# Causal masking of the attention scores: row maxima on the Vector engine, and the range of head pairs masked after the probabilities

A Trainium2 kernel in raw Bass, reviewed for correctness before it was run.

## The reference

~~~python
import numpy as np
import jax
import jax.numpy as jnp
def _softmax(x, axis=-1):
    return jax.nn.softmax(x, axis=axis)
def _gelu(x):
    return jax.nn.gelu(x, approximate=True)
def _silu(x):
    return jax.nn.silu(x)
def _sigmoid(x):
    return jax.nn.sigmoid(x)
def _layernorm(x, axis=-1, eps=1e-05):
    m = jnp.mean(x, axis=axis, keepdims=True)
    v = jnp.var(x, axis=axis, keepdims=True)
    return (x - m) / jnp.sqrt(v + eps)
def _scatter_add(tgt, idx, src, axis=0):
    return tgt.at[idx].add(src)
def _segment_sum(src, seg, n):
    return jax.ops.segment_sum(src, seg, n)
kernel_name = 'mk_prb_d2_jaxref_r4_fd5a7d'
def setup_inputs(seed: int=0):
    np.random.seed(seed)
    _w = jnp.asarray
    def _L0_attn_setup():
        import jax, jax.numpy as jnp
        import numpy as np
        B, T, D = (2, 512, 256)
        H = 16
        HD = D // H
        DL = 128
        NR = 64
        EPS = 1.1920929e-07
        def _rms_norm(x, w):
            ms = jnp.mean(jnp.square(x), axis=-1, keepdims=True)
            return x * jax.lax.rsqrt(ms + EPS) * w
        key = jax.random.key(seed)
        ks = jax.random.split(key, 10)
        s = 0.02
        return {'x': jax.random.normal(ks[0], (B, T, D), dtype=jnp.float32), 'W_DQ': jax.random.normal(ks[1], (DL, HD), dtype=jnp.float32) * s, 'W_UQ': jax.random.normal(ks[2], (HD, DL), dtype=jnp.float32) * s, 'W_DKV': jax.random.normal(ks[3], (2 * DL, HD), dtype=jnp.float32) * s, 'W_UKV': jax.random.normal(ks[4], (2 * HD, 2 * DL), dtype=jnp.float32) * s, 'W_QR': jax.random.normal(ks[5], (NR, HD), dtype=jnp.float32) * s, 'W_KR': jax.random.normal(ks[6], (NR, HD), dtype=jnp.float32) * s, 'W_O': jax.random.normal(ks[7], (HD, HD), dtype=jnp.float32) * s, 'q_norm_w': jnp.ones((HD,), dtype=jnp.float32), 'k_norm_w': jnp.ones((HD,), dtype=jnp.float32)}
    _L0_attn_in = _L0_attn_setup()
    def _L0_ffn_setup():
        import jax, jax.numpy as jnp
        import numpy as np
        SWIGLU_ALPHA = 1.702
        SWIGLU_LIMIT = 7.0
        TOP_K = 4
        key = jax.random.key(seed)
        k = jax.random.split(key, 5)
        B, S, D, E, I = (2, 256, 256, 8, 512)
        return {'hidden_states': jax.random.normal(k[0], (B, S, D), dtype=jnp.float32), 'router_weight': jax.random.normal(k[1], (E, D), dtype=jnp.float32) * 0.02, 'router_bias': jnp.zeros((E,), dtype=jnp.float32), 'gate_up_proj': jax.random.normal(k[2], (E, 2 * I, D), dtype=jnp.float32) * 0.02, 'gate_up_proj_bias': jnp.zeros((E, 2 * I), dtype=jnp.float32), 'down_proj': jax.random.normal(k[3], (E, D, I), dtype=jnp.float32) * 0.02, 'down_proj_bias': jnp.zeros((E, D), dtype=jnp.float32)}
    _L0_ffn_in = _L0_ffn_setup()
    def _L1_attn_setup():
        import jax, jax.numpy as jnp
        import numpy as np
        B, L, D, H = (2, 512, 256, 16)
        HD = D // H
        NEG = -1000000000.0
        def sparsemax(z):
            n = z.shape[-1]
            z_sorted = jnp.flip(jnp.sort(z, axis=-1), axis=-1)
            cssv = jnp.cumsum(z_sorted, axis=-1)
            r = jnp.arange(1, n + 1, dtype=z.dtype)
            support = 1.0 + r * z_sorted > cssv
            k = jnp.sum(support, axis=-1, keepdims=True)
            cssv_k = jnp.take_along_axis(cssv, k - 1, axis=-1)
            tau = (cssv_k - 1.0) / k.astype(z.dtype)
            return jnp.maximum(z - tau, 0.0)
        key = jax.random.key(seed)
        ks = jax.random.split(key, 5)
        s = 1.0 / np.sqrt(D)
        return {'x': jax.random.normal(ks[0], (B, L, D), dtype=jnp.float32), 'Wq': jax.random.normal(ks[1], (D, D), dtype=jnp.float32) * s, 'Wk': jax.random.normal(ks[2], (D, D), dtype=jnp.float32) * s, 'Wv': jax.random.normal(ks[3], (D, D), dtype=jnp.float32) * s, 'Wo': jax.random.normal(ks[4], (D, D), dtype=jnp.float32) * s}
    _L1_attn_in = _L1_attn_setup()
    def _L1_ffn_setup():
        import jax, jax.numpy as jnp
        import numpy as np
        B, S, D = (2, 512, 256)
        H, HKV = (16, 4)
        HD = D // H
        F, E, K = (512, 8, 2)
        THETA = 10000.0
        EPS = 1e-05
        def _rmsnorm(x, w):
            return x * jax.lax.rsqrt(jnp.mean(x * x, axis=-1, keepdims=True) + EPS) * w
        def _rope_cos_sin(seq_len, head_dim, theta):
            inv_freq = 1.0 / theta ** (jnp.arange(0, head_dim, 2, dtype=jnp.float32) / head_dim)
            freqs = jnp.arange(seq_len, dtype=jnp.float32)[:, None] * inv_freq
            return (jnp.cos(freqs), jnp.sin(freqs))
        def _apply_rope(x, cos, sin):
            x1, x2 = jnp.split(x, 2, axis=-1)
            c = cos[None, :, None, :]
            s = sin[None, :, None, :]
            return jnp.concatenate([x1 * c - x2 * s, x2 * c + x1 * s], axis=-1)
        key = jax.random.key(seed)
        ks = jax.random.split(key, 12)
        s = 0.02
        return {'hidden_states': jax.random.normal(ks[0], (B, S, D), jnp.float32), 'ln1_w': 1.0 + 0.1 * jax.random.normal(ks[1], (D,), jnp.float32), 'ln2_w': 1.0 + 0.1 * jax.random.normal(ks[2], (D,), jnp.float32), 'Wq': s * jax.random.normal(ks[3], (D, H * HD), jnp.float32), 'Wk': s * jax.random.normal(ks[4], (D, HKV * HD), jnp.float32), 'Wv': s * jax.random.normal(ks[5], (D, HKV * HD), jnp.float32), 'Wo': s * jax.random.normal(ks[6], (H * HD, D), jnp.float32), 'Wr': s * jax.random.normal(ks[7], (D, E), jnp.float32), 'Wg': s * jax.random.normal(ks[8], (E, D, F), jnp.float32), 'Wu': s * jax.random.normal(ks[9], (E, D, F), jnp.float32), 'Wd': s * jax.random.normal(ks[10], (E, F, D), jnp.float32)}
    _L1_ffn_in = _L1_ffn_setup()
    _d = {'L0_attn_x': _L0_attn_in['x'], 'L0_attn_W_DQ': _L0_attn_in['W_DQ'], 'L0_attn_W_UQ': _L0_attn_in['W_UQ'], 'L0_attn_W_DKV': _L0_attn_in['W_DKV'], 'L0_attn_W_UKV': _L0_attn_in['W_UKV'], 'L0_attn_W_QR': _L0_attn_in['W_QR'], 'L0_attn_W_KR': _L0_attn_in['W_KR'], 'L0_attn_W_O': _L0_attn_in['W_O'], 'L0_attn_q_norm_w': _L0_attn_in['q_norm_w'], 'L0_attn_k_norm_w': _L0_attn_in['k_norm_w'], 'L0_ffn_router_weight': _L0_ffn_in['router_weight'], 'L0_ffn_router_bias': _L0_ffn_in['router_bias'], 'L0_ffn_gate_up_proj': _L0_ffn_in['gate_up_proj'], 'L0_ffn_gate_up_proj_bias': _L0_ffn_in['gate_up_proj_bias'], 'L0_ffn_down_proj': _L0_ffn_in['down_proj'], 'L0_ffn_down_proj_bias': _L0_ffn_in['down_proj_bias'], 'L1_attn_Wq': _L1_attn_in['Wq'], 'L1_attn_Wk': _L1_attn_in['Wk'], 'L1_attn_Wv': _L1_attn_in['Wv'], 'L1_attn_Wo': _L1_attn_in['Wo'], 'L1_ffn_ln1_w': _L1_ffn_in['ln1_w'], 'L1_ffn_ln2_w': _L1_ffn_in['ln2_w'], 'L1_ffn_Wq': _L1_ffn_in['Wq'], 'L1_ffn_Wk': _L1_ffn_in['Wk'], 'L1_ffn_Wv': _L1_ffn_in['Wv'], 'L1_ffn_Wo': _L1_ffn_in['Wo'], 'L1_ffn_Wr': _L1_ffn_in['Wr'], 'L1_ffn_Wg': _L1_ffn_in['Wg'], 'L1_ffn_Wu': _L1_ffn_in['Wu'], 'L1_ffn_Wd': _L1_ffn_in['Wd']}
    _x0 = _d['L0_attn_x']
    _d['L0_attn_x'] = jax.random.normal(jax.random.fold_in(jax.random.key(seed), 1), (8, 512, 256), dtype=_x0.dtype)
    del _x0
    return _d
def reference(L0_attn_x, L0_attn_W_DQ, L0_attn_W_UQ, L0_attn_W_DKV, L0_attn_W_UKV, L0_attn_W_QR, L0_attn_W_KR, L0_attn_W_O, L0_attn_q_norm_w, L0_attn_k_norm_w, L0_ffn_router_weight, L0_ffn_router_bias, L0_ffn_gate_up_proj, L0_ffn_gate_up_proj_bias, L0_ffn_down_proj, L0_ffn_down_proj_bias, L1_attn_Wq, L1_attn_Wk, L1_attn_Wv, L1_attn_Wo, L1_ffn_ln1_w, L1_ffn_ln2_w, L1_ffn_Wq, L1_ffn_Wk, L1_ffn_Wv, L1_ffn_Wo, L1_ffn_Wr, L1_ffn_Wg, L1_ffn_Wu, L1_ffn_Wd):
    def _L0_attn_ref(x, W_DQ, W_UQ, W_DKV, W_UKV, W_QR, W_KR, W_O, q_norm_w, k_norm_w):
        import jax, jax.numpy as jnp
        import numpy as np
        B, T, D = (2, 512, 256)
        H = 16
        HD = D // H
        DL = 128
        NR = 64
        EPS = 1.1920929e-07
        def _rms_norm(x, w):
            ms = jnp.mean(jnp.square(x), axis=-1, keepdims=True)
            return x * jax.lax.rsqrt(ms + EPS) * w
        b, t, d = x.shape
        scale = HD ** (-0.5)
        xh = x.reshape(b, t, H, HD).transpose(0, 2, 1, 3)
        c_q = jnp.einsum('bhtd,ld->bhtl', xh, W_DQ)
        q_c = jnp.einsum('bhtl,dl->bhtd', c_q, W_UQ)
        q_c_norm = _rms_norm(q_c, q_norm_w)
        q_r = jnp.einsum('bhtd,rd->bhtr', q_c_norm, W_QR)
        q = jnp.concatenate([q_c_norm, q_r], axis=-1)
        c_kv = jnp.einsum('bhtd,ld->bhtl', xh, W_DKV)
        kv = jnp.einsum('bhtl,dl->bhtd', c_kv, W_UKV)
        k_c, v_c = (kv[..., :HD], kv[..., HD:])
        k_c_norm = _rms_norm(k_c, k_norm_w)
        k_r = jnp.einsum('bhtd,rd->bhtr', xh, W_KR)
        k = jnp.concatenate([k_c_norm, k_r], axis=-1)
        scores = jnp.einsum('bhqd,bhkd->bhqk', q, k) * scale
        causal = jnp.triu(jnp.full((t, t), -jnp.inf, dtype=scores.dtype), k=1)
        attn = jax.nn.softmax(scores + causal, axis=-1)
        ctx = jnp.einsum('bhqk,bhkd->bhqd', attn, v_c)
        out = jnp.einsum('bhtd,od->bhto', ctx, W_O)
        return out.transpose(0, 2, 1, 3).reshape(b, t, d)
    def _L0_ffn_ref(hidden_states, router_weight, router_bias, gate_up_proj, gate_up_proj_bias, down_proj, down_proj_bias):
        import jax, jax.numpy as jnp
        import numpy as np
        SWIGLU_ALPHA = 1.702
        SWIGLU_LIMIT = 7.0
        TOP_K = 4
        B, S, D = hidden_states.shape
        E = router_weight.shape[0]
        x = hidden_states.reshape(-1, D)
        N = x.shape[0]
        logits = x @ router_weight.T + router_bias
        topk_logits, topk_idx = jax.lax.top_k(logits, TOP_K)
        topk_w = jax.nn.softmax(topk_logits.astype(jnp.float32), axis=-1)
        combine = jnp.zeros((N, E), dtype=jnp.float32)
        combine = combine.at[jnp.arange(N)[:, None], topk_idx].set(topk_w)
        gate_up = jnp.einsum('nd,ejd->nej', x, gate_up_proj) + gate_up_proj_bias
        gate, up = jnp.split(gate_up, 2, axis=-1)
        gate = jnp.minimum(gate, SWIGLU_LIMIT)
        up = jnp.clip(up, -SWIGLU_LIMIT, SWIGLU_LIMIT)
        act = (up + 1.0) * gate * jax.nn.sigmoid(SWIGLU_ALPHA * gate)
        out = jnp.einsum('nei,edi->ned', act, down_proj) + down_proj_bias
        y = jnp.einsum('ned,ne->nd', out, combine.astype(out.dtype))
        return y.reshape(B, S, D)
    def _L1_attn_ref(x, Wq, Wk, Wv, Wo):
        import jax, jax.numpy as jnp
        import numpy as np
        B, L, D, H = (2, 512, 256, 16)
        HD = D // H
        NEG = -1000000000.0
        def sparsemax(z):
            n = z.shape[-1]
            z_sorted = jnp.flip(jnp.sort(z, axis=-1), axis=-1)
            cssv = jnp.cumsum(z_sorted, axis=-1)
            r = jnp.arange(1, n + 1, dtype=z.dtype)
            support = 1.0 + r * z_sorted > cssv
            k = jnp.sum(support, axis=-1, keepdims=True)
            cssv_k = jnp.take_along_axis(cssv, k - 1, axis=-1)
            tau = (cssv_k - 1.0) / k.astype(z.dtype)
            return jnp.maximum(z - tau, 0.0)
        b, l, d = x.shape
        def proj(W):
            return jnp.einsum('bld,ed->ble', x, W).reshape(b, l, H, HD).transpose(0, 2, 1, 3)
        q, k, v = (proj(Wq), proj(Wk), proj(Wv))
        scores = jnp.einsum('bhqd,bhkd->bhqk', q, k) / np.sqrt(HD)
        causal = jnp.tril(jnp.ones((l, l), dtype=bool))
        scores = jnp.where(causal, scores, NEG)
        attn = sparsemax(scores)
        out = jnp.einsum('bhqk,bhkd->bhqd', attn, v)
        out = out.transpose(0, 2, 1, 3).reshape(b, l, d)
        return jnp.einsum('bld,ed->ble', out, Wo)
    def _L1_ffn_ref(hidden_states, ln1_w, ln2_w, Wq, Wk, Wv, Wo, Wr, Wg, Wu, Wd):
        import jax, jax.numpy as jnp
        import numpy as np
        B, S, D = (2, 512, 256)
        H, HKV = (16, 4)
        HD = D // H
        F, E, K = (512, 8, 2)
        THETA = 10000.0
        EPS = 1e-05
        def _rmsnorm(x, w):
            return x * jax.lax.rsqrt(jnp.mean(x * x, axis=-1, keepdims=True) + EPS) * w
        def _rope_cos_sin(seq_len, head_dim, theta):
            inv_freq = 1.0 / theta ** (jnp.arange(0, head_dim, 2, dtype=jnp.float32) / head_dim)
            freqs = jnp.arange(seq_len, dtype=jnp.float32)[:, None] * inv_freq
            return (jnp.cos(freqs), jnp.sin(freqs))
        def _apply_rope(x, cos, sin):
            x1, x2 = jnp.split(x, 2, axis=-1)
            c = cos[None, :, None, :]
            s = sin[None, :, None, :]
            return jnp.concatenate([x1 * c - x2 * s, x2 * c + x1 * s], axis=-1)
        b, s, d = hidden_states.shape
        residual = hidden_states
        h = _rmsnorm(hidden_states, ln1_w)
        q = (h @ Wq).reshape(b, s, H, HD)
        k = (h @ Wk).reshape(b, s, HKV, HD)
        v = (h @ Wv).reshape(b, s, HKV, HD)
        cos, sin = _rope_cos_sin(s, HD, THETA)
        q = _apply_rope(q, cos, sin)
        k = _apply_rope(k, cos, sin)
        rep = H // HKV
        k = jnp.repeat(k, rep, axis=2)
        v = jnp.repeat(v, rep, axis=2)
        scores = jnp.einsum('bqhd,bkhd->bhqk', q, k) / np.sqrt(HD).astype(np.float32)
        causal = jnp.tril(jnp.ones((s, s), dtype=bool))
        scores = jnp.where(causal[None, None], scores, jnp.finfo(scores.dtype).min)
        attn = jax.nn.softmax(scores, axis=-1)
        ctx = jnp.einsum('bhqk,bkhd->bqhd', attn, v).reshape(b, s, H * HD)
        attn_out = ctx @ Wo
        h = jnp.clip(residual + attn_out, -100.0, 100.0)
        residual = h
        hn = _rmsnorm(h, ln2_w)
        flat = hn.reshape(b * s, d)
        logits = flat @ Wr
        probs = jax.nn.softmax(logits, axis=-1)
        topv, topi = jax.lax.top_k(probs, K)
        topv = topv / jnp.sum(topv, axis=-1, keepdims=True)
        w = jnp.sum(jax.nn.one_hot(topi, E, dtype=flat.dtype) * topv[..., None], axis=1)
        g = jnp.einsum('td,edf->etf', flat, Wg)
        u = jnp.einsum('td,edf->etf', flat, Wu)
        a = jax.nn.silu(g) * u
        o = jnp.einsum('etf,efd->etd', a, Wd)
        moe_out = jnp.einsum('te,etd->td', w, o).reshape(b, s, d)
        out = jnp.clip(residual + moe_out, -100.0, 100.0)
        return out
    x = L0_attn_x
    xn = _layernorm(x, axis=-1)
    x = x + _L0_attn_ref(xn, L0_attn_W_DQ, L0_attn_W_UQ, L0_attn_W_DKV, L0_attn_W_UKV, L0_attn_W_QR, L0_attn_W_KR, L0_attn_W_O, L0_attn_q_norm_w, L0_attn_k_norm_w) + _L0_ffn_ref(xn, L0_ffn_router_weight, L0_ffn_router_bias, L0_ffn_gate_up_proj, L0_ffn_gate_up_proj_bias, L0_ffn_down_proj, L0_ffn_down_proj_bias)
    xn = _layernorm(x, axis=-1)
    x = x + _L1_attn_ref(xn, L1_attn_Wq, L1_attn_Wk, L1_attn_Wv, L1_attn_Wo) + _L1_ffn_ref(xn, L1_ffn_ln1_w, L1_ffn_ln2_w, L1_ffn_Wq, L1_ffn_Wk, L1_ffn_Wv, L1_ffn_Wo, L1_ffn_Wr, L1_ffn_Wg, L1_ffn_Wu, L1_ffn_Wd)
    return x
_drawn_inputs = setup_inputs
def setup_inputs(seed=0):
    import zlib
    import numpy as np
    out = dict(_drawn_inputs(seed))
    spreads = {'L0_attn_q_norm_w': (1.0, 0.6),
     'L0_attn_k_norm_w': (1.0, 0.6),
     'L0_ffn_router_bias': (0.0, 0.1),
     'L0_ffn_gate_up_proj_bias': (0.0, 0.404),
     'L0_ffn_down_proj_bias': (0.0, 0.1)}
    factors = {'L0_attn_W_DQ': 8.0,
     'L0_attn_W_UQ': 8.0,
     'L0_attn_W_DKV': 8.0,
     'L0_attn_W_UKV': 8.0,
     'L0_attn_W_QR': 8.0,
     'L0_attn_W_KR': 8.0,
     'L0_attn_W_O': 8.0,
     'L1_ffn_ln1_w': 8.0,
     'L1_ffn_ln2_w': 8.0,
     'L1_ffn_Wq': 8.0,
     'L1_ffn_Wk': 8.0,
     'L1_ffn_Wv': 8.0,
     'L1_ffn_Wo': 8.0,
     'L1_ffn_Wr': 7.968,
     'L1_ffn_Wg': 6.982,
     'L1_ffn_Wu': 6.92,
     'L1_ffn_Wd': 6.9,
     'L1_attn_Wq': 8.0,
     'L1_attn_Wk': 7.973,
     'L1_attn_Wv': 7.683,
     'L1_attn_Wo': 7.723}
    for name, (base, spread) in spreads.items():
        noise = np.random.default_rng([zlib.crc32(name.encode()), seed]).standard_normal(out[name].shape)
        drawn = base * np.exp(spread * noise) if base else spread * noise
        out[name] = jnp.asarray(drawn.astype(out[name].dtype))
    for name, factor in factors.items():
        out[name] = (out[name] * factor).astype(out[name].dtype)
    return out
~~~

## The kernel before

This version passed the check below.

Parts that the change does not touch are left out, as marked.

~~~python
from contextlib import ExitStack
import numpy as np
import concourse.bass as bass
from concourse import mybir
P = 128
F32 = mybir.dt.float32
F32R = mybir.dt.float32r
BF16 = mybir.dt.bfloat16
I32 = mybir.dt.int32
ALU = mybir.AluOpType
ACT = mybir.ActivationFunctionType
AX = mybir.AxisListType
RMAX = bass.bass_isa.ReduceOp.max
B, T, D = 8, 512, 256
H, HD = 16, 16
HKV = 4
E, F = 8, 512
NT = T // P
DC = D // P
FC = F // P
NP = H // 2
NTOK = B * T
CHOICES = (4, 2)
TS = 256
XR = D + E
BLOCKS = NTOK // TS + 1
PAD_BLOCKS = 16
ROWS = (E * BLOCKS + PAD_BLOCKS) * TS
GU, DN = DC * 2 * F, FC * D
GB = 2 * GU + 16
TABLE = 80
TILES = tuple(NTOK * k // TS + E - 1 for k in CHOICES)
FIRST_TILE = (0, TILES[0])
PIECES = (15, 6)
SPANS = tuple((a, a - -6 * t // n) for a, t, n in zip((21, 138), TILES, PIECES))
FIRST_GATHERS = 55
PARTS = (slice(0, 4), slice(4, 10), slice(10, H))
FIRST_SCATTERS = (10, 5, 5, 10, 10, 8, 10, 5, 5, 5, 5, 10, 12, 12, 12, 4)
KINDS = ["mla"] * B + ["gqa"] * B + ["spm"] * B
SW = 64
SHIFT = 3 * HD
MASKED = -1.0e30
LN_EPS, QK_EPS, RMS_EPS = 1e-5, 1.1920929e-07, 1e-5
ALPHA, LIMIT = 1.702, 7.0
NEWTON = 21
Q_UNITS = []
K_UNITS = []
# ... lines 48 to 50 left out
NU = len(Q_UNITS)
PT_AT = {0: 0, 2: 512, 3: 768, 1: 896}
PT_W = 1280
class Chain:
    def __init__(self, eng, sem):
        self.eng, self.sem, self.n = eng, sem, 0
    def __call__(self, ins):
        self.n += 1
        ins.then_inc(self.sem, 1)
        self.eng.wait_ge(self.sem, self.n)
class Ring:
    def __init__(self, banks, releases, last):
        self.banks, self.releases, self.last = banks, releases, last
        self.uses, self.turn = 0, 0
        self.by = {engine: 0 for engine in releases}
        self.at, self.count, self.former, self.place = {}, {}, {}, {}
    def add(self, name, engine):
# ... lines 68 to 73 left out
        self.last[bank.name] = (self.releases[engine], self.by[engine])
    def change(self, banks):
        self.banks, self.turn = banks, 0
    def bank(self, name):
# ... lines 78 to 98 left out
def build(nc, dram, outs, ctx):
    def sb(name, shape, dt=F32, stack=ctx):
        if stack is not ctx:
            name = f"{name}_{nc.next_id()}"
        return stack.enter_context(nc.sbuf_tensor(name, shape, dt))
# ... lines 104 to 106 left out
    x1_dram = nc.dram_tensor("x1_scratch", [NTOK, D], F32).ap()
    z_dram = nc.dram_tensor("z_scratch", [NTOK, D], F32).ap()
    xs_dram = nc.dram_tensor("xs_scratch", [ROWS, XR], F32).ap()
    ys_dram = nc.dram_tensor("ys_scratch", [TILES[0] * TS, D], F32).ap()
    wu_dram = [nc.dram_tensor(f"wu{i}_scratch", [E, P, GB], F32).ap() for i in range(2)]
    wd_dram = [nc.dram_tensor(f"wd{i}_scratch", [E, P, 2 * DN], F32).ap() for i in range(2)]
    xs_blocks = xs_dram.rearrange("(n t p) d -> n p t d", p=P, t=2)
    ys_blocks = ys_dram.rearrange("(n t p) d -> n p t d", p=P, t=2)
    x1_rows = x1_dram.rearrange("(b t p) d -> b p t d", p=P, t=NT)
    z_rows = z_dram.rearrange("(b t p) d -> b p t d", p=P, t=NT)
    banks = [ctx.enter_context(nc.psum_tensor(f"bank{i}", [P, 512], F32)) for i in range(8)]
    x_banks, gate_bank, up_bank, down_bank = banks[0:2], banks[2], banks[3], banks[4]
    ident = sb("ident", [P, P])
    ident_bf = sb("ident_bf", [P, P], BF16)
    masks_bf = sb("masks_bf", [P, 2, 2, P], BF16)
    tie = sb("tie", [P, E, E])
    flag = sb("flag", [P, 8])
    minus_half = sb("minus_half", [P, NT])
    flag_all = sb("flag_all", [P, 8])
    upper = sb("upper", [P, P])
    ones = sb("ones", [P, P])
    pick = sb("pick", [P, 4, E])
    first = sb("first", [P, E])
    steps = sb("steps", [P, BLOCKS])
    count = sb("count", [P, TABLE])
    running = sb("running", [P, E])
    base = sb("base", [P, NT, E])
    slots = [sb("slots0", [P, B * NT, 4], I32), sb("slots1", [P, B * NT, 2], I32)]
    table = sb("table", [P, 2, TABLE], I32)
    ends = sb("ends", [P, E], I32)
    flag_int = sb("flag_int", [P, 1], I32)
    acc = sb("acc", [P, B * NT, D])
    V = [sb(f"V{i}", [P, NT, H, HD + 1]) for i in range(2)]
    xT = sb("xT", [P, DC, T])
    stats = [sb(f"stats{i}", [P, 64]) for i in range(2)]
    rt = sb("rt", [P, 8, NT * E])
    arena = -(-nc.sbuf_base // 32) * 32
    def sem_maker():
        made = []
        def new(name):
            s = nc.alloc_semaphore(f"{name}_{nc.next_id()}")
# ... lines 148 to 153 left out
    def setup(masks, pairs, fills):
        new, done = sem_maker()
        loaded, cast, filled = new("loaded"), new("cast"), new("filled")
        pairs = [(to[tuple(slice(None) for _ in to.shape)], dram[name]) for to, name in (
            (ident, "c_ident"), (masks, "c_masks"), (tie, "c_tie"), (upper, "c_upper"), (pick, "c_pick"),
            (first, "c_first"), (running, "c_first"), (steps, "c_steps"), (count, "c_count"))] + pairs
        with nc.Block() as block:
            @block.sync
            def _(sp):
                for to, frm in pairs:
                    sp.dma_start(to, frm).then_inc(loaded, 16)
                sp.wait_ge(loaded, 16 * len(pairs))
            @block.vector
            def _(dve):
                for i in range(2):
                    dve.memset(V[i][:, :, :, HD:HD + 1], 1.0).then_inc(filled, 1)
                dve.memset(flag[:, :], 0.0).then_inc(filled, 1)
                dve.memset(minus_half[:, :], -0.5).then_inc(filled, 1)
                dve.memset(ones[:, :], 1.0).then_inc(filled, 1)
                for to, value in fills:
                    dve.memset(to, value).then_inc(filled, 1)
                dve.wait_ge(loaded, 16 * len(pairs))
                dve.tensor_copy(ident_bf[:, :], ident[:, :]).then_inc(cast, 1)
                dve.tensor_copy(masks_bf[:, :, :, :], bcast(masks[:, :, :], 2, 2)).then_inc(cast, 1)
                dve.wait_ge(cast, 2)
                dve.wait_ge(filled, 5 + len(fills))
        done()
    def fold(weights, f):
        new, done = sem_maker()
        dq, uq, dkv, ukv, kr, qr, wo, bm = (f[name] for name in ("dq", "uq", "dkv", "ukv", "kr", "qr", "wo", "bm"))
        av, four = f["av"], f["four"]
        products, copied, value = new("products"), new("copied"), new("value")
        ps, pv = banks[0], banks[1]
        with nc.Block() as block:
            @block.tensor
            def _(pe):
                pe.matmul(ps[:, 0:16], dq[:, :], uq[:, :], start=True, stop=True)
                for c in range(2):
                    pe.matmul(ps[:, 16:32], dkv[:, c, :], ukv[:, c, 0:HD], start=(c == 0), stop=(c == 1))
                pe.matmul(ps[:, 32:48], kr[:, :], qr[:, :], start=True, stop=True)
                for c in range(2):
# ... lines 195 to 264 left out
    def tabulate_on(dve, chain, scratch, empty, cleared, tabled):
# ... lines 266 to 283 left out
        chain(dve.tensor_scalar(which[:, 0, :], which[:, 0, :], float(E - 1), None, ALU.min))
        dve.tensor_copy(table[:, 0, :], which[:, 2, :]).then_inc(tabled, 1)
        dve.tensor_copy(table[:, 1, :], which[:, 0, :]).then_inc(tabled, 1)
    def compact_slots(dve, chain, layer, scratch, tabled):
        k = CHOICES[layer]
        own = slots[layer][:, 0:B * NT, :].rearrange("p n k -> p (n k)")
        n, at, beyond, move = (scratch[name] for name in ("n", "at", "beyond", "move"))
        chain(dve.tensor_copy(at[:, 0, :], own))
        chain(dve.scalar_tensor_tensor(move[:, 0, :], n[:, 2, :], float(TS), first[:, :], ALU.mult, ALU.subtract))
        chain(dve.tensor_copy(move[:, 1, :], move[:, 0, :]))
        chain(dve.tensor_tensor(move[:, 1, 1:E], move[:, 0, 1:E], move[:, 0, 0:E - 1], ALU.subtract))
        chain(dve.tensor_tensor(beyond[:, :, :], bcast(at[:, 0, :], 2, E), bcast(first[:, :], 1, B * NT * k), ALU.is_ge))
        chain(dve.tensor_tensor(beyond[:, :, :], beyond[:, :, :], bcast(move[:, 1, :], 1, B * NT * k), ALU.mult))
        chain(dve.tensor_reduce(at[:, 1, :], beyond[:, :, :], AX.X, ALU.add))
        chain(dve.tensor_tensor(at[:, 0, :], at[:, 0, :], at[:, 1, :], ALU.add))
        dve.tensor_copy(own, at[:, 0, :]).then_inc(tabled, 1)
        dve.tensor_copy(running[:, :], first[:, :]).then_inc(tabled, 1)
        dve.wait_ge(tabled, 4)
    def pipeline(kinds, its, mems, em=None, general=False):
        new, done = sem_maker()
        nb = len(kinds)
        steps = nb * NP
        start = {kind: kinds.index(kind) for kind in kinds}
        rows_at = [sum(kind != "gqa" for kind in kinds[:n + 1]) for n in range(nb)]
        def loc(n):
# ... lines 309 to 311 left out
        def key_pair(G):
            return G - G % (NP // HKV) if kinds[G // NP] == "gqa" else G
        key_pairs = sorted({key_pair(G) for G in range(steps)})
        key_at = {G: key_pairs.index(key_pair(G)) for G in range(steps)}
        plan = {}
        for layer, (a, b) in enumerate(SPANS if em else ()):
            work = []
            for s in range(FIRST_TILE[layer], FIRST_TILE[layer] + TILES[layer] + 1):
                cur, prev = s < FIRST_TILE[layer] + TILES[layer], s > FIRST_TILE[layer]
                ups = [[("gate", s, m), ("up", s, m)] if cur else [] for m in range(2)]
                downs = [[("down", s - 1, m)] if prev else [] for m in range(2)]
                if layer == 0:
                    work += ups[0] + ups[1][:1] + downs[0] + ups[1][1:] + downs[1]
                else:
                    work += ups[0] + downs[0] + ups[1] + downs[1]
            for G in range(a, b):
                own = work[PIECES[layer] * (G - a):PIECES[layer] * (G - a + 1)]
                plan[G] = [own[len(own) * q // 6:len(own) * (q + 1) // 6] for q in range(6)]
        begins, ends_at = [a for a, _ in SPANS], [b for _, b in SPANS]
        def layer_of(s):
            return int(s >= FIRST_TILE[1])
        def last_tile(s):
            return s + 1 in (FIRST_TILE[1], FIRST_TILE[1] + TILES[1])
        def tiles_to(s):
            return FIRST_TILE[layer_of(s)] + TILES[layer_of(s)]
        wide, narrow = (banks[0:4], banks[4:8]), (banks[0:2], banks[5:8])
        last = {}
        x_full, x_act, x_dve = new("x_full"), new("x_act"), new("x_dve")
        s_full, s_act, s_dve = new("s_full"), new("s_act"), new("s_dve")
        first_banks = (banks[0:2], banks[2:8]) if general else wide
        X = Ring(first_banks[0], {"act": x_act, "dve": x_dve}, last)
        S = Ring(first_banks[1], {"act": s_act, "dve": s_dve}, last)
        dve_step, pool_step, pt_ready = new("dve_step"), new("pool_step"), new("pt_ready")
        rows_in = new("rows_in")
        var_ready, std_ready, xn_ready = new("var_ready"), new("std_ready"), new("xn_ready")
# ... lines 347 to 397 left out
        with block as block:
            @block.tensor
            def _(pe):
# ... lines 401 to 417 left out
                def up(s, m, side):
# ... lines 419 to 429 left out
                    for h in range(2):
                        if h and m == 0 and side == 1 and not last_tile(s):
                            turn_x(s + 1)
                        terms = [(part, x, k) for part, x in ((0, em["xh"]), (0, em["xl"]), (GU, em["xh"]))
                                 for k in range(DC)]
                        for n, (part, x, k) in enumerate(terms):
                            col = part + 2 * F * k + first_col + P * (2 * m + h)
                            mm = pe.matmul(bank[:, TS * h:TS * (h + 1)], gu[:, col:col + P],
                                           x[s % 2][:, TS * k:TS * (k + 1)],
                                           start=(n == 0), stop=(n == len(terms) - 1))
                    mm.then_inc(full, 1)
                def down(s, half):
# ... lines 442 to 450 left out
                    for n, (a, part, j) in enumerate(terms):
                        tok = TS * (j % 2) + P * half
                        mm = pe.matmul(down_bank[:, D * half:D * (half + 1)], a[s % 2][:, j // 2, tok:tok + P],
                                       dn[:, part + D * j:part + D * (j + 1)],
                                       start=(n == 0), stop=(n == len(terms) - 1))
                    mm.then_inc(y_full, 1)
                def experts(G, q, some=slice(None)):
                    for what, s, i in plan[G][q][some]:
                        if what == "gate":
                            up(s, i, 0)
                        elif what == "up":
                            up(s, i, 1)
                        else:
                            down(s, i)
                def scores(which, G, units):
                    mem = mems[kinds[G // NP]]
                    bare = which == "k" and G in plan
                    masks_last = which == "q" and len(S.banks) == len(units)
                    side = 0 if which == "q" else 1
                    def mask(u, start):
                        unit = (Q_UNITS if which == "q" else K_UNITS)[u]
                        diag = min(first + (P * blk if which == "q" else 0) for _, blk, first, _ in unit)
                        return pe.matmul(S.bank((which, G, u))[:, diag:diag + P * len(unit)], ident_bf[:, :],
                                         masks_bf[:, side, 0:len(unit), :].rearrange("p n k -> p (n k)"),
                                         start=start, stop=not start, skip_group_check=True)
                    for u in units:
                        name = (which, G, u)
                        S.add(name, "dve" if which == "q" else "act")
                        if S.former[name]:
                            pe.wait_ge(*S.former[name])
                        bank = S.bank(name)
                        unit = (Q_UNITS if which == "q" else K_UNITS)[u]
                        if not bare and not masks_last:
                            mask(u, True)
                        for n, (j, blk, first, width) in enumerate(unit):
                            begin = n == 0 and (bare or masks_last)
                            end = n == len(unit) - 1 and not masks_last
                            ks = mem["ksT"][key_at[G] % 2][j]
                            if which == "q":
                                mm = pe.matmul(bank[:, first:first + width], mem["qsT"][:, P * blk:P * (blk + 1)],
                                               ks[:, 0:width], start=begin, stop=end, skip_group_check=True)
                            else:
                                mm = pe.matmul(bank[:, first:first + width], ks[:, P * blk:P * (blk + 1)],
                                               mem["qaT"][:, T - width:T], start=begin, stop=end, skip_group_check=True)
                        if not masks_last:
                            mm.then_inc(s_full, 1)
                    if masks_last:
                        for u in units:
                            mask(u, False).then_inc(s_full, 1)
                def turn_rows(n):
# ... lines 501 to 504 left out
                def project(n, t):
# ... lines 506 to 514 left out
                    cols = 512 if kind == "spm" else 384
                    if kind == "spm" and loc(n) == 0 and t == 0 and not general:
                        pe.wait_ge(w_in, 32)
                    bank = take(f"proj{n}.{t}a", "act")
# ... lines 519 to 530 left out
                    pe.wait_ge(stack_ready, G + 1)
                    turn_q(f"Tq{G}", G)
                    if key_pair(G) != G:
                        return
                    ks = mems[kinds[G // NP]]["kst"]
                    turn(f"Tk{G}", "act", [ks[:, t, :, :].rearrange("p j n -> p (j n)") for t in range(NT)])
                def shifted(G):
                    pe.wait_ge(shift_ready, G + 1)
                    turn_q(f"Ta{G}", G)
                def keys_in(G):
                    pe.wait_ge(x_act, X.count[f"Tk{G}" if key_pair(G) == G else f"Tq{G}"])
                    pe.wait_ge(k_half, key_at[G] + 1)
                def outputs(G):
                    n, p = divmod(G, NP)
                    pt = mems[kinds[n]]["pt"]
                    if G in plan:
                        pe.wait_ge(pt_ready, 4 * (1 + sorted(plan).index(G)))
                    else:
                        pe.wait_ge(s_act, S.count[("k", G, NU - 1)])
                    bank = take(f"O{G}", "act")
                    for kbs in ((0, 1), (3, 2)):
                        for j in range(2):
                            for half, kb in enumerate(kbs):
                                h = 2 * p + j
                                vh = h // (H // HKV) if kinds[n] == "gqa" else h
                                q0 = 32 * (2 * j + half)
                                mm = pe.matmul(bank[q0:q0 + HD + 1, P * kb:T], V[n % 2][:, kb, vh, :],
                                               pt[:, j, PT_AT[kb]:PT_AT[kb] + T - P * kb],
                                               start=(kb < 2), stop=(kb >= 2), skip_group_check=True)
                    mm.then_inc(x_full, 1)
                def outputs_by_rows(G):
                    pe.wait_ge(x_act, X.count[f"O{G}"])
# ... lines 563 to 572 left out
                def attention_out(n):
                    mem = mems[kinds[n]]
                    pe.wait_ge(x_act, X.count[f"Tc{n}.1"])
                    if is_at(n, "spm") and loc(n) == 0 and not general:
                        pe.wait_ge(wo_in, 16)
                    for i in range(2):
# ... lines 579 to 959 left out
            def _(pool):
# ... lines 961 to 970 left out
                def stack(G):
                    n, p = divmod(G, NP)
                    mem, kind = mems[kinds[n]], kinds[n]
                    if p == 0:
# ... lines 975 to 978 left out
                        else:
                            pool.wait_ge(mla_ready, len(PARTS) * loc(n) + 1)
                    if kind == "mla":
                        for i, heads in enumerate(PARTS):
                            if i and 2 * p == heads.start:
                                pool.wait_ge(mla_ready, len(PARTS) * loc(n) + i + 1)
                    own_keys = key_pair(G) == G
                    if G >= 1 and own_keys:
# ... lines 987 to 1015 left out
                    pool.tensor_copy(ks[:, :, :, HD:2 * HD], ks[:, :, :, 0:HD]).then_inc(stack_ready, 1)
                def clear(G, j):
                    pt = mems[kinds[G // NP]]["pt"]
                    pool.wait_ge(s_act, S.count[("k", G, NU // 2 * (j + 1) - 1)])
                    for first, size in ((0, 1024), (768, 256)):
                        blocks = pt[:, j, first:first + size].rearrange("p (n q) -> p n q", n=2)[:, :, 0:P]
                        pool.affine_select(out=blocks, in_=blocks, pattern=[[0, 2], [1, P]], compare_op=ALU.is_ge, fill=0.0,
                                           base=0, channel_multiplier=-1).then_inc(pt_ready, 1)
                def row_std(n):
                    small = stats[n % 2]
# ... lines 1026 to 1099 left out
                for G in range(steps):
                    n, p = divmod(G, NP)
                    nxt = n + 1 < nb
                    if G in plan:
                        experts(G, 0)
                    if is_at(n + 1, "gqa") and p == 0:
# ... lines 1106 to 1108 left out
                    if nxt and p == 0:
                        if kinds[n + 1] == "gqa":
                            row_rms(n + 1)
                        else:
                            row_std(n + 1)
                    if G in plan:
                        experts(G, 1)
                    if is_at(n + 1, "mla") and 2 <= p <= 5:
                        head_rms(n + 1, p - 2)
                    if G in plan:
                        experts(G, 2)
                        clear(G, 0)
                        clear(G, 1)
                        for q in range(3, 6):
                            experts(G, q)
# ... lines 1124 to 1126 left out
                        route_scatter(b, t, k)
                    if is_at(n - 1, "gqa") and p == 3:
                        hidden_rms(n - 1)
                    if em and ends_at[0] < G <= ends_at[0] + CHOICES[0]:
                        for i in range(2):
                            gather(0, G - ends_at[0] - 1, i)
                    if em and 0 <= G - FIRST_GATHERS < NP:
                        gather(1, (G - FIRST_GATHERS) // 2, (G - FIRST_GATHERS) % 2)
                    if is_at(n, "gqa") and loc(n) + 2 < B:
                        gather(loc(n) + 2, p // 2, p % 2)
                    if is_at(n - 2, "gqa") and loc(n - 2) + 1 < B:
                        scatter(n - 2, p)
                    if is_at(n - 1, "gqa") and loc(n - 1) == B - 1 and p == NP - 1:
                        for i in range(NP):
                            scatter(n - 1, i)
                    for b, k in tail_plan.get(G, ()):
                        add_outputs(b, k)
                if em:
                    pool.wait_ge(shift_ready, steps)
                    pool.partition_all_reduce(flag_all[:, :], flag[:, :], P, RMAX).then_inc(reduced, 1)
            @block.scalar
            def _(act):
                late = []
                def gate(g):
                    if layer_of(g // 2) == 0:
                        act.wait_ge(g_used, g + 1)
                        if g >= 1:
                            act.wait_ge(a_ready, g)
                        act.activation(em["th"][:, :], em["gc"][:, :], ACT.Tanh,
                                       scale=ALPHA / 2).then_inc(th_ready, 1)
                    else:
# ... lines 1158 to 1178 left out
                def experts(G, q, some=slice(None)):
                    for what, s, i in plan[G][q][some]:
                        if what == "up":
                            highs()
# ... lines 1183 to 1230 left out
                def take_qk(G):
# ... lines 1232 to 1239 left out
                    act.activation(keys[1][SW:P, :], bank[SW:P, :], ACT.Copy).then_inc(x_act, 1)
                def probabilities(G, units):
                    kind = kinds[G // NP]
                    if G >= 1:
# ... lines 1244 to 1375 left out
            def _(dve):
                chain = Chain(dve, dve_step)
                late = []
                def pick_weight(s):
# ... lines 1380 to 1385 left out
                    dve.wait_ge(wsel_step, s + 1)
                    dve.tensor_reduce(em["wsel"][s % 3][:, :], em["wtmp"][:, :, :], AX.X, ALU.add).then_inc(wsel_ready, 1)
                def rest(s):
                    dve.wait_ge(xh_ready, s + 1)
                    dve.tensor_tensor(em["xl"][s % 2][:, :], X.bank(f"Xs{s}")[:, :], em["xh"][s % 2][:, :].bitcast(F32),
                                      ALU.subtract).then_inc(x_dve, 1)
                def clip_gate(g):
# ... lines 1393 to 1397 left out
                    for h in range(2):
                        j = 2 * m + h
                        ins = dve.tensor_scalar(em["gc"][:, TS * h:TS * (h + 1)], gate_bank[:, TS * h:TS * (h + 1)],
                                                bias[:, j:j + 1], LIMIT, ALU.add, ALU.min)
                    ins.then_inc(g_used, 1)
                def clip_up(g):
                    s, m = g // 2, g % 2
# ... lines 1405 to 1409 left out
                    for h in range(2):
                        j = FC + 2 * m + h
                        ins = dve.tensor_scalar(t[:, TS * h:TS * (h + 1)], up_bank[:, TS * h:TS * (h + 1)],
                                                bias[:, j:j + 1], LIMIT + 1.0, ALU.add, ALU.min)
                    ins.then_inc(u_used, 1)
                def multiply(g):
                    t = em["t"][g % 2]
# ... lines 1417 to 1526 left out
                def rotate(n, t):
                    b, mem = loc(n), mems["gqa"]
                    part, heads = (0, H) if t is not None else (1, HKV)
                    blks = slice(t, t + 1) if t is not None else slice(0, NT)
                    dve.wait_ge(proj_ready["gqa"], 2 * (NT * b + (NT - 1 if t is None else t) + 1))
                    rows_qk = mem["qk"][n % 2][:, blks, part, 0:HD * heads]
# ... lines 1533 to 1547 left out
                    dve.tensor_tensor(v[1], v[1], tmp[1], ALU.add).then_inc(gqa_ready, 1)
                held = {}
                def maxima(G, units):
                    mem, spm = mems[kinds[G // NP]], kinds[G // NP] == "spm"
                    st, top = mem["st"], mem.get("top")
                    kept = held.setdefault(G, [])
                    for u in units:
                        bank = S.bank(("q", G, u))
                        dve.wait_ge(s_full, S.full(("q", G, u)))
                        for i, (j, t, first, width) in enumerate(Q_UNITS[u]):
                            end = i == len(Q_UNITS[u]) - 1
                            r = 2 * t + j
                            if spm:
                                ins = dve.max(top[:, 0, r, :], bank[:, first:first + width])
                            else:
                                ins = dve.reduce_max(st[:, 0, r:r + 1], bank[:, first:first + width], AX.X)
                            if end and not general:
                                ins.then_inc(s_dve, 1)
                            else:
                                ins.then_inc(dve_step, 1)
                                chain.n += 1
                            kept.append((r, bank, first, width))
                def shift(G):
                    mem, spm = mems[kinds[G // NP]], kinds[G // NP] == "spm"
                    st, top, qs = mem["st"], mem.get("top"), mem["qst"][G % 2]
                    dve.wait_ge(dve_step, chain.n)
                    if not general:
                        dve.wait_ge(s_dve, S.count[("q", G, NU - 1)])
                    if not spm:
                        chain(dve.tensor_scalar(st[:, 1, :], st[:, 0, :], -1.0, None, ALU.mult))
                    else:
                        if G == NP * start["spm"] and not general:
                            dve.wait_ge(w_in, 32)
                        z = top[:, 0, :, :]
                        chain(dve.tensor_tensor(top[:, 1, :, :], z, z[:, :, 0:1].broadcast_to([P, 8, 8]), ALU.subtract))
                        rel = top[:, 1, :, :].rearrange("p r k -> p (r k)")
                        chain(dve.tensor_tensor_scan(top[:, 2, :, :].rearrange("p r k -> p (r k)"),
                                                     mem["keep"][:, 0, :], rel, 0.0, ALU.mult, ALU.add))
                        chain(dve.tensor_tensor(top[:, 3, :, :].rearrange("p r k -> p (r k)"), rel,
                                                mem["keep"][:, 1, :], ALU.mult))
                        chain(dve.scalar_tensor_tensor(top[:, 4, :, :].rearrange("p r k -> p (r k)"),
                                                       top[:, 3, :, :].rearrange("p r k -> p (r k)"), 1.0,
                                                       top[:, 2, :, :].rearrange("p r k -> p (r k)"), ALU.add, ALU.is_gt))
                        chain(dve.tensor_reduce(st[:, 2, :], top[:, 4, :, :], AX.X, ALU.add))
                        chain(dve.tensor_tensor(top[:, 3, :, :], top[:, 1, :, :], top[:, 4, :, :], ALU.mult))
                        chain(dve.tensor_reduce(st[:, 3, :], top[:, 3, :, :], AX.X, ALU.add))
                        chain(dve.reciprocal(st[:, 4, :], st[:, 2, :]))
                        chain(dve.scalar_tensor_tensor(st[:, 5, :], st[:, 3, :], -1.0, st[:, 4, :], ALU.add, ALU.mult))
                        chain(dve.scalar_tensor_tensor(st[:, 1, :], st[:, 5, :], -1.0, z[:, :, 0], ALU.mult, ALU.subtract))
                        if not general:
                            chain(dve.tensor_tensor(flag[:, :], flag[:, :], top[:, 4, :, 7], ALU.max))
                        else:
                            newton(G, held[G], mem)
                    rv = st[:, 1, :].rearrange("p (t j) -> p t j", j=2)
                    chain(dve.tensor_copy(qs[:, :, :, SHIFT].bitcast(F32R), rv))
                    dve.tensor_tensor(qs[:, :, :, SHIFT + 1], rv, qs[:, :, :, SHIFT], ALU.subtract).then_inc(shift_ready, 1)
                def newton(G, kept, mem):
                    st = mem["st"]
                    with dve.Fori(0, NEWTON):
                        for r, bank, first, width in kept:
                            region = bank[:, first:first + width]
                            junk = mem["junk"][:, 0:width]
                            dve.scalar_tensor_tensor(junk, region, st[:, 1, r:r + 1], mem["zero"][:, 0:width],
                                                     ALU.add, ALU.max, accum_out=st[:, 2, r:r + 1])
                            dve.drain()
                            dve.scalar_tensor_tensor(junk, region, st[:, 1, r:r + 1], mem["zero"][:, 0:width],
                                                     ALU.add, ALU.is_gt, accum_out=st[:, 3, r:r + 1])
                            dve.drain()
                        dve.reciprocal(st[:, 4, :], st[:, 3, :])
                        dve.drain()
                        dve.scalar_tensor_tensor(st[:, 5, :], st[:, 2, :], -1.0, st[:, 4, :], ALU.add, ALU.mult)
                        dve.drain()
                        dve.tensor_tensor(st[:, 1, :], st[:, 1, :], st[:, 5, :], ALU.subtract)
                        dve.drain()
                    for u in range(NU):
                        dve.tensor_copy(st[:, 6, u:u + 1], st[:, 1, u:u + 1]).then_inc(s_dve, 1)
                def heads_out(G):
                    n, p = divmod(G, NP)
# ... lines 1626 to 1637 left out
                    else:
# ... lines 1639 to 1646 left out
                        if kinds[n] == "gqa" and p == NP - 1:
                            ins.then_inc(ctx_ready, 1)
                        else:
                            chain(ins)
# ... lines 1651 to 1654 left out
                def residual(n):
                    b = loc(n)
                    for i in range(2):
# ... lines 1658 to 1665 left out
                        else:
# ... lines 1667 to 1670 left out
                            dve.tensor_scalar(acc[:, NT * b + 2 * i:NT * b + 2 * i + 2, :], xb[:, two, :], 100.0, -100.0,
                                              ALU.min, ALU.max).then_inc(h_ready, 1)
                def hidden_mean(n):
                    small = stats[n % 2]
# ... lines 1675 to 1773 left out
                def finals(b):
                    rows = slice(NT * b, NT * (b + 1))
                    dve.wait_ge(added[b % 4], 16 * NT * CHOICES[1] * (b // 4 + 1))
                    dve.tensor_scalar(acc[:, rows, :], acc[:, rows, :], 100.0, -100.0, ALU.min, ALU.max).then_inc(clipped, 1)
                    dve.wait_ge(clipped, b + 1)
                    if b < B - 1:
# ... lines 1780 to 1921 left out
                if em:
                    dve.wait_ge(reduced, 1)
                    dve.reduce_max(flag[:, 0:1], flag_all[:, :], AX.X).then_inc(folded, 1)
                    dve.wait_ge(folded, 1)
                    dve.tensor_copy(flag_int[:, :], flag[:, 0:1]).then_inc(folded, 1)
                    dve.wait_ge(folded, 2)
        done()
    def load(pairs, fills=()):
        new, done = sem_maker()
        loaded, filled = new("loaded"), new("filled")
        with nc.Block() as block:
            @block.sync
            def _(sp):
                for to, frm in pairs:
                    sp.dma_start(to, frm).then_inc(loaded, 16)
                sp.wait_ge(loaded, 16 * len(pairs))
            @block.vector
            def _(dve):
                for to, value in fills:
                    dve.memset(to, value).then_inc(filled, 1)
                if fills:
                    dve.wait_ge(filled, len(fills))
        done()
    at = Area(nc, arena)
# ... lines 1946 to 2069 left out
def kernel(**inputs):
# ... lines 2071 to 2084 left out
    data = {
# ... lines 2086 to 2096 left out
        "c_keep": everywhere(np.stack([np.tile(np.r_[f4(0), np.ones(7, f4)], 8), np.tile(np.arange(1, 9, dtype=f4), 8)])),
        "c_rope": np.ascontiguousarray(rope.reshape(NT, P, 2, HD // 2).transpose(1, 0, 2, 3)),
        "dq": np.tile(a["L0_attn_W_DQ"], (1, 8)),
        "uq": a["L0_attn_W_UQ"].T,
        "dkv": chunks(np.tile(a["L0_attn_W_DKV"], (1, 8))),
        "ukv": chunks(a["L0_attn_W_UKV"].T),
        "kr": np.tile(a["L0_attn_W_KR"], (1, 8)),
# ... lines 2104 to 2124 left out
    dram = {k[3:]: nc.dram_tensor(k, list(v.shape), mybir.dt.from_np(v.dtype), kind="ExternalInput").ap()
            for k, v in data.items()}
    outs = {"out": nc.dram_tensor("out", [NTOK, D], F32, kind="ExternalOutput").ap()}
# ... lines 2128 to 2131 left out
~~~

## The change

The change takes causal-mask matmuls off the tensor engine. For the two softmax attentions, the query-side scores are no longer seeded with a mask product. The Vector engine adds a bf16 mask row called `causal` and reduces to the negated row maximum in one `tensor_tensor_reduce`, which also removes the separate negation in `shift`. On the key side, the scheme already used while the experts run (unmasked scores, then `affine_select` zeroes the upper triangle of the probabilities) is extended to every head pair from the start of the first expert span to the end of the second.

~~~diff
--- before.py
+++ after.py
@@ -118,8 +118,9 @@
     x_banks, gate_bank, up_bank, down_bank = banks[0:2], banks[2], banks[3], banks[4]
     ident = sb("ident", [P, P])
     ident_bf = sb("ident_bf", [P, P], BF16)
     masks_bf = sb("masks_bf", [P, 2, 2, P], BF16)
+    causal = sb("causal", [P, T], BF16)
     tie = sb("tie", [P, E, E])
     flag = sb("flag", [P, 8])
     minus_half = sb("minus_half", [P, NT])
     flag_all = sb("flag_all", [P, 8])
@@ -169,15 +170,17 @@
                     dve.memset(V[i][:, :, :, HD:HD + 1], 1.0).then_inc(filled, 1)
                 dve.memset(flag[:, :], 0.0).then_inc(filled, 1)
                 dve.memset(minus_half[:, :], -0.5).then_inc(filled, 1)
                 dve.memset(ones[:, :], 1.0).then_inc(filled, 1)
+                dve.memset(causal[:, 0:T - P], 0.0).then_inc(filled, 1)
                 for to, value in fills:
                     dve.memset(to, value).then_inc(filled, 1)
                 dve.wait_ge(loaded, 16 * len(pairs))
                 dve.tensor_copy(ident_bf[:, :], ident[:, :]).then_inc(cast, 1)
                 dve.tensor_copy(masks_bf[:, :, :, :], bcast(masks[:, :, :], 2, 2)).then_inc(cast, 1)
-                dve.wait_ge(cast, 2)
-                dve.wait_ge(filled, 5 + len(fills))
+                dve.tensor_copy(causal[:, T - P:T], masks[:, 0, :]).then_inc(cast, 1)
+                dve.wait_ge(cast, 3)
+                dve.wait_ge(filled, 6 + len(fills))
         done()
     def fold(weights, f):
         new, done = sem_maker()
         dq, uq, dkv, ukv, kr, qr, wo, bm = (f[name] for name in ("dq", "uq", "dkv", "ukv", "kr", "qr", "wo", "bm"))
@@ -327,8 +330,9 @@
             for G in range(a, b):
                 own = work[PIECES[layer] * (G - a):PIECES[layer] * (G - a + 1)]
                 plan[G] = [own[len(own) * q // 6:len(own) * (q + 1) // 6] for q in range(6)]
         begins, ends_at = [a for a, _ in SPANS], [b for _, b in SPANS]
+        bare_pairs = range(begins[0], ends_at[1]) if em else range(0)
         def layer_of(s):
             return int(s >= FIRST_TILE[1])
         def last_tile(s):
             return s + 1 in (FIRST_TILE[1], FIRST_TILE[1] + TILES[1])
@@ -463,10 +467,11 @@
                         else:
                             down(s, i)
                 def scores(which, G, units):
                     mem = mems[kinds[G // NP]]
-                    bare = which == "k" and G in plan
-                    masks_last = which == "q" and len(S.banks) == len(units)
+                    sparse_rows = kinds[G // NP] == "spm"
+                    bare = G in bare_pairs if which == "k" else not sparse_rows
+                    masks_last = which == "q" and sparse_rows and len(S.banks) == len(units)
                     side = 0 if which == "q" else 1
                     def mask(u, start):
                         unit = (Q_UNITS if which == "q" else K_UNITS)[u]
                         diag = min(first + (P * blk if which == "q" else 0) for _, blk, first, _ in unit)
@@ -542,10 +547,10 @@
                     pe.wait_ge(k_half, key_at[G] + 1)
                 def outputs(G):
                     n, p = divmod(G, NP)
                     pt = mems[kinds[n]]["pt"]
-                    if G in plan:
-                        pe.wait_ge(pt_ready, 4 * (1 + sorted(plan).index(G)))
+                    if G in bare_pairs:
+                        pe.wait_ge(pt_ready, 4 * (1 + bare_pairs.index(G)))
                     else:
                         pe.wait_ge(s_act, S.count[("k", G, NU - 1)])
                     bank = take(f"O{G}", "act")
                     for kbs in ((0, 1), (3, 2)):
@@ -1138,8 +1143,11 @@
                         scatter(n - 2, p)
                     if is_at(n - 1, "gqa") and loc(n - 1) == B - 1 and p == NP - 1:
                         for i in range(NP):
                             scatter(n - 1, i)
+                    if G in bare_pairs and G not in plan:
+                        clear(G, 0)
+                        clear(G, 1)
                     for b, k in tail_plan.get(G, ()):
                         add_outputs(b, k)
                 if em:
                     pool.wait_ge(shift_ready, steps)
@@ -1559,9 +1567,11 @@
                             r = 2 * t + j
                             if spm:
                                 ins = dve.max(top[:, 0, r, :], bank[:, first:first + width])
                             else:
-                                ins = dve.reduce_max(st[:, 0, r:r + 1], bank[:, first:first + width], AX.X)
+                                scored = bank[:, first:first + width]
+                                ins = dve.tensor_tensor_reduce(scored, scored, causal[:, T - width:T], -1.0, -MASKED,
+                                                               ALU.add, ALU.min, st[:, 1, r:r + 1])
                             if end and not general:
                                 ins.then_inc(s_dve, 1)
                             else:
                                 ins.then_inc(dve_step, 1)
@@ -1572,11 +1582,9 @@
                     st, top, qs = mem["st"], mem.get("top"), mem["qst"][G % 2]
                     dve.wait_ge(dve_step, chain.n)
                     if not general:
                         dve.wait_ge(s_dve, S.count[("q", G, NU - 1)])
-                    if not spm:
-                        chain(dve.tensor_scalar(st[:, 1, :], st[:, 0, :], -1.0, None, ALU.mult))
-                    else:
+                    if spm:
                         if G == NP * start["spm"] and not general:
                             dve.wait_ge(w_in, 32)
                         z = top[:, 0, :, :]
                         chain(dve.tensor_tensor(top[:, 1, :, :], z, z[:, :, 0:1].broadcast_to([P, 8, 8]), ALU.subtract))
~~~

## The check

The check is the build for the chip, then a run in the instruction-level simulator with its race detector on. The run must end, and the outputs must be finite and agree with the reference within bounds. The ways it can end:

A. it passes
B. a data race: two accesses to the same memory (SBUF, PSUM or DRAM) that nothing orders, a PSUM bank conflict among them
C. a semaphore race: a wait that different increments can meet, or an increment or clear that is not ordered with a wait and can change what the wait sees
D. deadlock or hang: instructions wait on each other for ever, whether the build finds the cycle, the simulator stops, or the run times out
E. NaN or inf turns up in an output or on the way
F. wrong values: finite, but they differ from the reference by more than the check allows
G. a read of memory that was never written or still holds another tile's data, or an access out of bounds
H. the build refuses the kernel: no space, an operand or instruction that the hardware rules do not allow, or a check of the builder such as low-precision accumulation
I. the chip stops the program with an error

## The review, before the run

**Range of the new key-side path.** `TILES` is (71, 39), so `SPANS` is (21, 50) and (138, 177). `bare_pairs` is therefore 21..176. With `KINDS` in order, mla is G 0..63, gqa 64..127 and spm 128..191. Before, `G in plan` reached only mla and spm. All 64 gqa pairs are now unmasked for the first time.

**Numerics of unmasked gqa (least trust).** The subtracted shift is the maximum over causal keys only. Future keys in a diagonal block keep their raw score and pass through the exponential before `clear` zeroes them.
- The gqa input is RMS-normalised and scaled by `ln1_w`, about 8. `Wq` and `Wk` have spread 0.02·8 = 0.16.
- So q and k entries have spread 16·8·0.16 ≈ 20.5. A 16-term dot product over 4 has spread about 420.
- Query 0 has one legal key and 127 future ones in its block. Differences of several hundred are certain, and fp32 exp overflows above about 88.
- ACT therefore writes +inf into `pt`.

The earlier users were safe. mla scores have a spread of a few units, and spm is a sparsemax with no exponential.

`affine_select(... fill=0.0)` would remove the inf if it is a true select. It acts only after the ACT instruction has produced inf and Pool has read it. A finite check on the way stops there; otherwise the final values could be right.

**Query-side mask.** `causal[:, T - width:T]` ends in the 128-column diagonal mask and is zero before it, matching width P·(t+1). With scale -1 and a min starting from 1e30, the result is -max in `st[:, 1, r]`, the value `shift` used to compute. Masked entries stay near 1e30, finite. One operand is PSUM, one SBUF, and the PSUM write is fp32.

**PSUM bits.** With `bare` true for softmax rows, the first matmul of a unit has start=True and clears the bank. A second segment overwrites its own clear columns. The key side already did this. `s_full` still rises once per unit. On the query side spm keeps its old flags, and so does the `general` run.

**Bank reuse.** The reduction now writes its bank. PE waits on `s_dve` of the unit's last instruction, and in-order DVE completion covers the first. `clip_gate` already relies on this with two writes and one `g_used`.

**`st[:, 1]` reuse.** The last `tensor_tensor` of `shift(G)` reads `rv` outside the chain, and `maxima(G+1)` now writes that column. It is a same-engine write after read in program order, probably also ordered through `shift_ready` and PE. Small risk.

**`pt_ready`.** Each `clear(G, j)` gives 2, so 4 per pair. Every G in 21..176 is cleared exactly once, in plan or at the end of the iteration, in ascending order. The wait `4 * (1 + bare_pairs.index(G))` matches. With `em` absent, `range(0)` disables it.

**Deadlock.** Outside the plan, `clear(G)` follows `hidden_rms`, `gather` and `scatter` on Pool, while PE's `outputs(G)` waits for it. A cycle through them needs one of those to depend on `outputs(G)`. They use results of earlier batches; G = 135, with eight scatters of the last gqa batch, is the tightest. The hidden loops leave some risk.

**Setup.** `filled` rises 6 plus fills and `cast` 3, both waited. The memset and copy of `causal` cover disjoint columns, so it is fully written. It costs 1 KiB per partition; the arena's slack is not visible.

**Builder.** The operands of `tensor_tensor_reduce` (bf16 mask, PSUM in place, min accumulation) look legal, with a small chance of refusal.

A 22%, B 6%, C 1%, D 8%, E 50%, F 5%, G 1%, H 6%, I 1%.

Forecast: E.

## The result

The version produced NaN or inf.

~~~text
NonfiniteError: dt.float32@bank6_set:[[512, 128], [1, 512]]_acted has 392 nonfinite elements, 0.59814453125%
~~~

## The repair

A later version passed the same check. Against the failing version:

~~~diff
--- before.py
+++ after.py
@@ -325,19 +325,19 @@
                 downs = [[("down", s - 1, m)] if prev else [] for m in range(2)]
                 if layer == 0:
                     work += ups[0] + ups[1][:1] + downs[0] + ups[1][1:] + downs[1]
                 else:
                     work += ups[0] + downs[0] + ups[1] + downs[1]
             for G in range(a, b):
                 own = work[PIECES[layer] * (G - a):PIECES[layer] * (G - a + 1)]
                 plan[G] = [own[len(own) * q // 6:len(own) * (q + 1) // 6] for q in range(6)]
         begins, ends_at = [a for a, _ in SPANS], [b for _, b in SPANS]
-        bare_pairs = range(begins[0], ends_at[1]) if em else range(0)
+        bare_pairs = [G for G in range(begins[0], ends_at[1]) if kinds[G // NP] != "gqa"] if em else []
         def layer_of(s):
             return int(s >= FIRST_TILE[1])
         def last_tile(s):
             return s + 1 in (FIRST_TILE[1], FIRST_TILE[1] + TILES[1])
         def tiles_to(s):
             return FIRST_TILE[layer_of(s)] + TILES[layer_of(s)]
         wide, narrow = (banks[0:4], banks[4:8]), (banks[0:2], banks[5:8])
         last = {}
         x_full, x_act, x_dve = new("x_full"), new("x_act"), new("x_dve")
~~~

## Why

**The fault.** Two lines of the change cause it together: `bare_pairs = range(begins[0], ends_at[1]) if em else range(0)` and `bare = G in bare_pairs if which == "k" else not sparse_rows`. `SPANS` works out to (21, 50) and (138, 177), so the range is 21..176. It contains every gqa pair, G 64..127. The old test `G in plan` held only for 21..49 and 138..176, which are mla and spm pairs.

For a bare pair, `if not bare and not masks_last: mask(u, True)` is skipped. The key-side bank then holds score minus row shift, with nothing added to the future keys. The shift is the maximum over legal keys only, since `maxima` adds `causal` before it reduces. A future key may therefore stand above the shift, and its exponent is positive.

**The arithmetic.** In gqa, q and k entries have spread about 16·8·0.16 = 20.5, and a 16-term product over 4 has spread about 420. An fp32 exponential overflows above about 88. A future key that beats the legal maximum usually beats it by more than that.

**The message.** The named tensor is 128 by 512, or 65536 elements; 392 of them is 0.598 %, as printed. `bank6` belongs to the score ring in both layouts (`banks[4:8]` and `banks[5:8]`). The suffix `_acted` suggests the result of an activation over that bank, before Pool's `clear` can zero anything.

The count fits as well. In the diagonal block of key block 0, query i has i+1 legal keys and 127−i future ones. If scores are exchangeable, about (127−i)/(i+2) of the future keys exceed the legal maximum. Summed over i this is about 445, and somewhat fewer exceed it by 88. The diagonal blocks of key blocks 1, 2 and 3 would give about 49, 27 and 19. The tensor is therefore probably the unit with key block 0; this is an estimate.

**The repair.** One line changes: `bare_pairs` becomes a list that leaves out pairs where `kinds[G // NP]` is `"gqa"`. For those pairs:
- `bare` is false on the key side, so the mask matmul again puts future keys far below the shift before the exponential.
- `outputs` goes back to `pe.wait_ge(s_act, S.count[("k", G, NU - 1)])`.
- Pool no longer runs `clear` for them.

The semaphore counts stay consistent, because every pair in `plan` is an mla or spm pair and so stays in the list, and outside the plan the same list decides both the clears and `4 * (1 + bare_pairs.index(G))`. This is a cure: the large exponent is no longer formed.

**What has nothing to do with it.** The repaired version keeps the `causal` tile, the `tensor_tensor_reduce`, the unseeded query-side scores for mla and gqa, and the wider range for mla (50..63) and spm (128..137). It passed with all of them.

**Not settled.** The pair and head of the message are not known, and the lines of `probabilities` that apply the exponential are left out. Whether the outputs would have been right after `affine_select(... fill=0.0)` had the run gone on was not run.

## On a chip

Nothing shown settles it. In the code `outputs` waits for `pt_ready`, so the matmul would read `pt` only after `affine_select` had put 0.0 over the future keys; if that instruction truly selects, an inf there would vanish, and if it multiplied, the inf would become NaN. The Trainium skill's ScalarE page on activation LUTs says that exp overflows far positive, that out-of-range inputs are clamped and that +Inf gives +Inf for exp, but not which value a large finite input returns.

## The review in hindsight

The forecast was right, in letter and in cause. The deciding step was to list which attention kind each G in 21..176 belongs to, to see that "All 64 gqa pairs are now unmasked for the first time", and then to work out the score spread of about 420 against an overflow limit near 88. Placing the overflow in the ACT result, ahead of Pool's clear, matches the `_acted` tensor in the message.

One claim was stated without working: "mla scores have a spread of a few units". It bore weight, because mla pairs 50..63 also became bare. The inputs support it: the first 16 entries of q and k are RMS-normalised before the scores, and the other 64 come from the normalised q and from the layer-normalised input, which leaves a normalised part of spread about 2 and a `W_QR`/`W_KR` part of about 1. The repaired version keeps those pairs bare and passed.

## What to carry to other kernels

When masking moves from before an exponential to after it, the masked entries are exponentiated raw. Check how far a masked score can stand above a maximum taken over legal entries only, with the input scales in numbers, and compare it with the overflow limit. When a condition such as `G in plan` is widened to a range, list every kind of work the new range takes in: a trick that was safe for mla and spm overflowed for gqa. Zeroing the entries later does not satisfy a check that looks at the activation's own result.
